# A change to a kernel

A Trainium2 kernel in raw Bass. Each change is traced through the code before it is run; then its result is given, and at the end why.

## The kernel

This version passes the check below. Parts that the changes do not touch are left out, as marked.

~~~python
from contextlib import ExitStack
import concourse.bass as bass
from concourse import mybir
F32 = mybir.dt.float32
BF16 = mybir.dt.bfloat16
I32 = mybir.dt.int32
U32 = mybir.dt.uint32
ALU = mybir.AluOpType
ACT = mybir.ActivationFunctionType
AX = mybir.AxisListType
RMAX = bass.bass_isa.ReduceOp.max
B, T, C = 32, 100, 128
H, D = 16, 8
S = 1444
E, TOPK = 8, 2
G = 4
NG = B // G
GT = G * T
Q4 = 4
NQ = H // Q4
# ... lines 21 to 27 stand in the diff
ROWS = SLOTS * 16
UNITS = 2
UC = 4 * 2 * T
KC = (482, 482, 480)
NU = KT * UNITS
SS = 3
# ... lines 34 to 41 stand in the diff
    return LAST if t == KT - 1 else 128
def build(nc, xT, xn, ctxT, Wrkvg, brkvg, mix, WoT, vec_c, bias_t, dec_in, eta_in,
          Wq, Wk, Wv, Wxo, gate_wT, gate_b, dec_all_in, headsel_in, w1, w2, w3, b12, b3, ident_in, iota_in, out):
    with ExitStack() as ctx:
        def sb(name, shape, dt=F32):
# ... lines 47 to 62 stand in the diff
        vecc = sb("vecc", [C, 4])
        bias_s = sb("bias_s", [T, 4, C])
        dec = sb("dec", [128, Q4])
# ... lines 66 to 73 left out
        x1 = sb("x1", [T, B + 1, C])
        dec_all = sb("dec_all", [1, 2, H])
# ... lines 76 to 83 stand in the diff
        def view(off, n, dt=F32, rows=128):
            v = arena[0:rows, off:off + n]
            if dt != F32:
                v = v.bitcast(dt)
            return v
        at = [0]
        def carve(n):
            o = at[0]
            at[0] += n
            assert at[0] <= ARENA, at[0]
            return o
# ... lines 95 to 99 left out
        state = [view(carve(256), 256) for _ in range(2)]
        decayed = view(carve(256), 256)
# ... lines 102 to 106 left out
        at[0] = over_wkv
# ... lines 108 to 112 left out
        at[0] = stage2
        kst0 = carve(PAIRS * S // 2)
        kres = view(carve(KC[0]), KC[0])
        kpart = view(carve(3 * S // 2), 3 * S // 2, dt=BF16).rearrange("p (s n) -> p s n", s=3)
        over_k = at[0]
        ctx_s = [view(carve(S), S) for _ in range(2)]
# ... lines 119 to 125 stand in the diff
        attnT = view(carve(T), T)
        at[0] = kst0
# ... lines 128 to 133 stand in the diff
        osum = [per_batch(view(carve(G * C), G * C, rows=T)) for _ in range(2)]
        attT = [view(carve(GT), GT) for _ in range(2)]
# ... lines 136 to 140 left out
        at[0] = 0
# ... lines 142 to 150 left out
        at[0] = stage2
# ... lines 152 to 158 left out
        ps = ctx.enter_context(nc.psum_tensor("ps", [128, 8, 512], F32))
        wrkvg_in = sem("wrkvg_in")
        consts_in = sem("consts_in")
# ... lines 162 to 165 left out
        proj_done = sem("proj_done")
        bias_done = sem("bias_done")
        sig_done = sem("sig_done")
        gated = sem("gated")
# ... lines 170 to 173 left out
        rkv_out = [sem(f"rkv_out{i}") for i in range(2)]
        rkv_in = sem("rkv_in")
        chain = sem("chain")
        step_ss = sem("step_ss")
        step_n = sem("step_n")
# ... lines 179 to 184 stand in the diff
        wkv_out = sem("wkv_out")
# ... lines 186 to 197 left out
        qpart_ready = sem("qpart_ready")
# ... lines 199 to 205 stand in the diff
        score1 = sem("score1")
# ... lines 207 to 209 left out
        scored = sem("scored")
# ... lines 211 to 216 left out
        kbound_ready = sem("kbound_ready")
# ... lines 218 to 224 left out
        cw_ready = sem("cw_ready")
# ... lines 226 to 232 left out
        h3_posted = sem("h3_posted")
# ... lines 234 to 240 stand in the diff
        var3 = sem("var3")
# ... lines 242 to 244 left out
        def passed(eng):
            eng.sem_inc(waits_passed, 1)
        def chained(eng, sm, base):
            n = [0]
            def link(ins):
                n[0] += 1
                ins.then_inc(sm, 1)
                eng.wait_ge(sm, base + n[0])
# ... lines 253 to 255 left out
        def _(sp):
            def load_x(g):
                sp.dma_start(xg[g % 2][:, :, 1:T + 1], xT[:, g * G:(g + 1) * G, :]).then_inc(xg_in[g % 2], 16)
# ... lines 259 to 270 stand in the diff
            def redistribute(g):
                sp.wait_ge(rkv_out[g % 2], 16 * (g // 2) + 32)
# ... lines 273 to 280 left out
            for g in range(NG):
                if g + 3 < NG:
                    sp.wait_ge(proj_done, g + 1 + 2)
                    load_x(g + 3)
                sp.wait_ge(rkv_ready, g + 1)
                sp.dma_start(rkv_d[g * G:(g + 1) * G].rearrange("b t n -> t b n"),
                             rkv_nat[g % 2][:, :, :]).then_inc(rkv_out[g % 2], 16)
# ... lines 288 to 303 stand in the diff
            def move_q(src, u):
                for s in range(SLOTS):
                    for e in range(2):
# ... lines 307 to 317 stand in the diff
                sp.dma_start(xin[u][:, :, :], xn[bass.ds(g * G, G)].rearrange("b t n -> t b n")
# ... lines 319 to 342 left out
            for u in range(2):
                sp.wait_ge(q_out[u], 16 * (NG // 2 + 1))
            for dst, src in zip(wexp, (w1, w2, w3)):
# ... lines 346 to 366 stand in the diff
                    sp.wait_ge(out_ready, g + 1)
                    passed(sp)
                    sp.dma_start(out[bass.ds(g * G, G)].rearrange("b t n -> t b n"), fin[u][:, :, :]
                                 ).then_inc(out_stored[u], 16)
            for u in range(2):
                sp.wait_ge(out_stored[u], 16 * (NG // 2 + 1))
        @block.tensor
        def _(pe):
# ... lines 375 to 386 stand in the diff
                    g = gg * 2 + u
                    pe.wait_ge(xg_in[u], 16 * (gg + 1))
                    pe.wait_ge(bias_done, g + 1)
                    for b in range(G):
                        o = ps[0:T, 4 * u + b, :]
# ... lines 392 to 404 stand in the diff
                    last = nc.tensor.transpose(ps[:, u, b * T:(b + 1) * T], natw[u][:, b, :], ident[0:T, 0:T])
# ... lines 406 to 426 left out
            def bound():
                return nc.tensor.matmul(ps[0:1, 7, 0:H], kbound[:], headsel[:], start=True, stop=True)
# ... lines 429 to 450 left out
            def pv_unit(b, u, n):
                if n == 0:
                    pe.wait_ge(acc_copied, b + 1)
                pe.wait_ge(exp_done, NU * (b + 1) + n + 1)
                if n >= NU - 2:
                    passed(pe)
                pv(u, n, n % SS, n // 2).then_inc(pv_done, 1)
# ... lines 458 to 470 stand in the diff
                elif name == "attn":
                    last = nc.tensor.transpose(ps[:, 7, 0:T], attn[:, :, :], ident[0:T, 0:T])
                else:
                    last = nc.tensor.matmul(ps[0:T, 7, 0:C], attnT[:, :], wxo_s[:], start=True, stop=True)
                last.then_inc(chore_posted, 1)
            def attention(b, u):
                pe.wait_ge(flag_ready, b + 1)
# ... lines 478 to 483 stand in the diff
                    for n in range(NU):
                        if n < SS:
                            pe.wait_ge(exp_done, NU * (b + 1) - SS + n + 1)
                        else:
                            pe.wait_ge(score1_read, NU * b + n - SS + 1)
# ... lines 489 to 512 left out
            pe.wait_ge(stage2_set, 1)
# ... lines 514 to 519 stand in the diff
                attention(2 * i + 1, 1)
            for n in (NU - 2, NU - 1):
# ... lines 522 to 545 left out
            def weighted_bias(g, u, part):
                if part == 0:
                    pe.wait_ge(cw_ready, g + 1)
                    for b in range(G):
                        last = nc.tensor.transpose(ps[0:E, 0, b * T:(b + 1) * T], cw[u][:, b, :], ident[0:T, 0:T])
                    last.then_inc(cwT_posted, 1)
                else:
                    pe.wait_ge(cwT_ready, g + 1)
                    passed(pe)
                    for b in range(G):
                        last = nc.tensor.matmul(ps[0:T, 1, b * C:(b + 1) * C], cwT[u][:, b * T:(b + 1) * T],
                                                b3_s[:, :], start=True, stop=True)
                    last.then_inc(base_posted, 1)
# ... lines 559 to 573 left out
            def experts(g, u, last):
                for e in range(E + 2):
                    if e < E:
                        layer1(g, u, e)
                    if 1 <= e <= E:
# ... lines 579 to 586 stand in the diff
                        logits(g + 1, 1 - u)
# ... lines 588 to 596 left out
        def _(act):
# ... lines 598 to 603 left out
            with act.Fori(0, NG // 2) as gg:
                for u in range(2):
                    g = gg * 2 + u
                    act.wait_ge(bias_done, g + 3)
                    nc.scalar.activation(kv_sq[:, :, :], nat[u][:, :, C:3 * C], ACT.Square).then_inc(kv_squared, 1)
                    act.wait_ge(gated, g + 1)
                    act.wait_ge(rkv_out[u], 8 * (g - u) + 16)
                    nc.scalar.activation(rkv_nat[u][:, :, 0:C], nat[u][:, :, 0:C], ACT.Sigmoid).then_inc(sig_done, 1)
# ... lines 612 to 617 stand in the diff
                with act.Fori(0, T) as t:
# ... lines 619 to 640 stand in the diff
            def scaled_wkv(g, u):
                act.wait_ge(wkvT_posted, g + 1)
                nc.scalar.activation(attT[u][:, :], ps[:, u, 0:GT], ACT.Identity, scale=vecc[:, 0:1],
                                     bias=vecc[:, 1:2]).then_inc(attT_ready, 1)
# ... lines 645 to 662 left out
            def exps(b, u):
# ... lines 664 to 666 left out
                with act.If(flag):
                    for n in range(NU):
# ... lines 669 to 671 left out
                        nc.scalar.activation(pexp[n % SS][0:m, :], dif[n % 2][0:m, :], ACT.Exp,
                                             scale=float(D) ** -0.5).then_inc(exp_done, 1)
                with act.Else():
                    for n in range(NU):
# ... lines 676 to 678 left out
                        nc.scalar.activation(pexp[n % SS][0:m, :].rearrange("p (a n) -> p a n", a=2),
                                             ps[0:m, 2 * (n % SS):2 * (n % SS) + 2, 0:400], ACT.Exp,
                                             scale=float(D) ** -0.5).then_inc(exp_done, 1)
# ... lines 682 to 684 left out
            def std(o):
                nc.scalar.activation(sm3[:, o + 40:o + 44],
                                     sm3[:, o + 32:o + 40].rearrange("p (h n) -> p h n", n=2)[:, :, 1],
                                     ACT.Sqrt, bias=eps_s[0:T]).then_inc(std3, 1)
# ... lines 689 to 691 left out
            def relus(g, u, first, last):
                for e in range(E + 1):
                    if e < E:
# ... lines 695 to 708 stand in the diff
                if not last:
                    gate_exps(g + 1, 1 - u)
            act.wait_ge(var3, 1)
# ... lines 712 to 718 left out
            act.wait_ge(var3, 2 * NG)
# ... lines 720 to 725 stand in the diff
# ... lines 726 to 728 left out
                for e in range(2):
                    nc.gpsimd.memset(vst[u][:, :, :, 16 * e + D:16 * e + D + 1], 1.0).then_inc(pool_set, 1)
# ... lines 731 to 763 left out
# ... lines 764 to 772 stand in the diff
            dve.sem_inc(exp_done, NU)
            link, n = chained(dve, chain, 0)
# ... lines 775 to 778 left out
# ... lines 779 to 785 stand in the diff
            V.tensor_tensor(w_now[:, :, :], wrkvg[:, :, :], mix_s[:].unsqueeze(2).broadcast_to([C, 4, C]),
                            ALU.mult).then_inc(mixed_w, 1)
            V.tensor_tensor(w_prev[:, :, :], wrkvg[:, :, :], mixc_s[:].unsqueeze(2).broadcast_to([C, 4, C]),
                            ALU.mult).then_inc(mixed_w, 1)
            dve.wait_ge(consts_in, 16 * 16)
            n_pre = n[0]
            n_a = 3
# ... lines 793 to 799 stand in the diff
                dve.wait_ge(kv_squared, g + 1)
                V.tensor_reduce(nrm[:, :, :], kv_sq[:, :, :].rearrange("p b (h d) -> p b h d", d=D), AX.X,
                                ALU.add).then_inc(norm2_ready, 1)
# ... lines 803 to 832 left out
            link(V.scalar_tensor_tensor(clip_test[:, 3, :], clip_test[:, 2, :], 28.0, clip_test[:, 1, :], ALU.mult,
                                        ALU.subtract))
# ... lines 835 to 848 stand in the diff
                                       ).then_inc(chore_taken, 1)
# ... lines 850 to 875 stand in the diff
                return tile[:, bass.ds(t, 1), o:o + 32].rearrange("p o (h d) -> p (o h) d", d=D)
# ... lines 877 to 946 left out
            for h in range(4):
                w = wkv[:, 1:T + 1, 8 * h:8 * h + 8]
                last = V.tensor_scalar(w, w, small[:, 64 + 2 * h:65 + 2 * h], small[:, 84 + h:85 + h],
# ... lines 950 to 958 stand in the diff
# ... lines 959 to 961 left out
                V.tensor_tensor(osum[u][:, :, :], osum[u][:, :, :], xin[u][:, :, :], ALU.add).then_inc(x_added, 1)
# ... lines 963 to 990 left out
            def x1_group(g, u, base, split):
                link, n = chained(dve, chain, base)
                mix_in(link, g, u)
                if split:
# ... lines 995 to 1001 stand in the diff
            with dve.Fori(0, NG // 2 - 1) as gg:
# ... lines 1003 to 1005 left out
            base2 = base_c + (NG - 1) * n_c
# ... lines 1007 to 1013 stand in the diff
                dve.wait_ge(chain, base + 1)
                if not isinstance(b, int):
                    dve.wait_ge(amax_ready, b)
                V.tensor_scalar(flags[0:1, 1 + u:2 + u], clip_test[0:1, 0, 0:1], SCORE_BOUND * float(D) ** 0.5,
                                None, ALU.is_gt).then_inc(flag_ready, 1)
                dve.wait_ge(flag_ready, b + 1)
                dve.sem_inc(chore_taken, 1)
# ... lines 1021 to 1033 left out
            def take_attn(posted):
                dve.wait_ge(chore_posted, posted)
                V.tensor_copy(attnT[:, :], ps[:, 7, 0:T]).then_inc(chore_taken, 1)
            def take_out(b, posted):
                dve.wait_ge(chore_posted, posted)
                xb = x1[:, bass.ds(b, 1), :].rearrange("p o n -> p (o n)")
# ... lines 1040 to 1054 stand in the diff
                    take_attn(posted)
                else:
                    take_out(b, posted)
            def attention(b, u, base):
# ... lines 1059 to 1062 left out
                with dve.If(flag):
                    for n in range(NU):
                        un, m = n % 2, rows_of(n // 2)
                        dve.wait_ge(score1, NU * b + n + 1)
                        src = ps[0:m, 2 * (n % SS):2 * (n % SS) + 2, 0:400]
                        dst = rmax[0:m, un * UC:(un + 1) * UC].rearrange("p (a n) -> p a n", a=2)
# ... lines 1069 to 1076 left out
                    for n in range(NU):
                        un, m = n % 2, rows_of(n // 2)
                        dve.wait_ge(scored, NU * b + n + 1)
                        dve.wait_ge(exp_done, NU * (b + 1) + n - 1)
                        V.tensor_tensor(dif[un][0:m, :].rearrange("p (a n) -> p a n", a=2),
# ... lines 1082 to 1098 stand in the diff
            base2 += B * n_b
# ... lines 1100 to 1170 left out
            n_pro = 12
# ... lines 1172 to 1183 stand in the diff
                        dve.wait_ge(h3_used, g * E + e + 2)
# ... lines 1185 to 1188 left out
                    if e in OWN:
# ... lines 1190 to 1195 stand in the diff
                        prepare(link, g + 1, 1 - u, NEXT[e], 2 * g + 2)
                dve.wait_ge(h3_used, g * E + E + 2)
                stats(link, lambda b: x2[u][:, b, :], POST)
                if not last_one:
                    assert n[0] == n_3 - first, n
# ... lines 1201 to 1207 stand in the diff
            assert n[0] == n_pro, n
# ... lines 1209 to 1217 left out
def kernel(**inputs):
# ... lines 1219 to 1222 left out
    A, X, F = "L0_attn_", "L0_xattn_", "L0_ffn_"
# ... lines 1224 to 1258 left out
~~~

## The check

Each version is built for the chip and then run in the instruction-level simulator with its race detector on. The run must end, and the outputs must be finite and agree with the reference within bounds. A version can fail by a data race, a semaphore race, a deadlock, NaN or inf, wrong values, a read of memory that it has not written, or a refusal by the build. The simulator fills memory that was never written with NaN and refuses most reads of bytes that still belong to an earlier tile.

## Change 1, to the kernel above

~~~diff
--- before.py
+++ after.py
@@ -21,7 +21,7 @@
 KT = (S + 127) // 128
 LAST = S - (KT - 1) * 128
 PAIRS = H // 2
-ARENA = 38800
+ARENA = 41900
 SLOTS = 6
 K_PART = (0, 0, 0, 1, 1, 2)
 Q_PART = (0, 1, 2, 0, 1, 0)
@@ -34,8 +34,8 @@
 MAXN = (D ** 0.5) * 2.0
 SCORE_BOUND = 64.0
 STEPS = 5
-CHORES = ((1, "k0"), (5, "k1"), (9, "k2"), (11, "v0"), (14, "bound"), (15, "v1"), (17, "v2"), (19, "sums"),
-          (21, "attn"), (22, "out"))
+CHORES = ((1, "k0"), (5, "k1"), (9, "k2"), (17, "bound"), (19, "sums"), (21, "attn"), (23, "out"))
+SPREADS = ((11, "v0"), (12, "v1"), (13, "v2"))
 NCH = len(CHORES)
 CHORE = {name: i for i, (_, name) in enumerate(CHORES)}
 def rows_of(t):
@@ -47,16 +47,15 @@
             return ctx.enter_context(nc.sbuf_tensor(name, shape, dt))
         def sem(name):
             return ctx.enter_context(nc.semaphore(name))
+        v_d = nc.dram_tensor("v_d", (B, 128, KT * C), F32).ap()
         rkv_d = nc.dram_tensor("rkv_d", (B, T, 3 * C), F32).ap()
         wkv_d = nc.dram_tensor("wkv_d", (B, T, C), F32).ap()
         qparts_d = nc.dram_tensor("qparts_d", (3, C, B * T), BF16).ap()
         kparts_d = nc.dram_tensor("kparts_d", (2, 3, C, S), BF16).ap()
         ident = sb("ident", [128, 128])
         iota = sb("iota", [128, E])
-        wrkvg = sb("wrkvg", [C, 4, C])
         w_now = sb("w_now", [C, 4, C])
         w_prev = sb("w_prev", [C, 4, C])
-        b_rkvg = sb("b_rkvg", [T, 4 * C])
         mix_s = sb("mix_s", [C, 4])
         mixc_s = sb("mixc_s", [C, 4])
         wo_s = sb("wo_s", [C, C])
@@ -76,8 +75,8 @@
         clip_test = sb("clip_test", [1, 4, H])
         flags = sb("flags", [1, 4], I32)
         headsel = sb("headsel", [C, H])
-        qabs = sb("qabs", [C, B + 1])
-        kabs = sb("kabs", [C, 4])
+        qabs = sb("qabs", [C, B + 2])
+        kabs = sb("kabs", [C, 2])
         kbound = sb("kbound", [C, 1])
         gate = sb("gate", [T, B, C])
         arena = sb("arena", [128, ARENA])
@@ -119,7 +118,10 @@
         qst = [view(carve(PAIRS * T), PAIRS * T, dt=BF16, rows=ROWS).rearrange(
             "p (h e t) -> p h e t", h=PAIRS, e=2) for _ in range(2)]
         vst = [view(carve(KT * 256), KT * 256).rearrange("p (k h n) -> p k h n", k=KT, h=PAIRS) for _ in range(2)]
+        over_pexp = at[0]
         pexp = [view(carve(UC), UC) for _ in range(SS)]
+        vbuf = [view(carve(KT * C), KT * C) for _ in range(2)]
+        over_acc = at[0]
         acc_s = view(carve(4 * T), 4 * T)
         rden = view(carve(H), H, rows=T)
         attn = view(carve(C), C, rows=T).rearrange("p (h d) -> p h d", h=H)
@@ -128,6 +130,8 @@
         rkv_nat = [per_batch(view(carve(G * 3 * C), G * 3 * C, rows=T)) for _ in range(2)]
         nat = [per_batch(view(carve(G * 512), G * 512, rows=T)) for _ in range(2)]
         assert at[0] <= over_k
+        b_rkvg = view(over_pexp, 4 * C, rows=T)
+        wrkvg = view(over_acc, 4 * C).rearrange("p (w n) -> p w n", w=4)
         at[0] = 0
         natw = [per_batch(view(carve(G * C), G * C, rows=T)) for _ in range(2)]
         xin = [per_batch(view(carve(G * C), G * C, rows=T)) for _ in range(2)]
@@ -179,6 +183,12 @@
         recur = sem("recur")
         act_recur = sem("act_recur")
         rprod_ready = sem("rprod_ready")
+        vbuf_set = sem("vbuf_set")
+        v_posted = sem("v_posted")
+        v_copied = sem("v_copied")
+        v_out = [sem(f"v_out{i}") for i in range(2)]
+        v_in = [sem(f"v_in{i}") for i in range(2)]
+        v_spread = sem("v_spread")
         clip_sig = sem("clip_sig")
         clip_flag = sem("clip_flag")
         wkv_ready = sem("wkv_ready")
@@ -199,7 +209,7 @@
         q_out = [sem(f"q_out{i}") for i in range(2)]
         ctx_in = [sem(f"ctx_in{i}") for i in range(2)]
         kpart_ready = sem("kpart_ready")
-        kpart_out = sem("kpart_out")
+        kpart_out = [sem(f"kpart_out{i}") for i in range(3)]
         kst_in = [sem(f"kst_in{i}") for i in range(2)]
         chore_posted = sem("chore_posted")
         chore_taken = sem("chore_taken")
@@ -234,7 +244,7 @@
         h3_used = sem("h3_used")
         out_stored = [sem(f"out_stored{i}") for i in range(2)]
         PRE, POST = 0, 64
-        PRO = 7
+        PRO = 8
         out_ready = sem("out_ready")
         waits_passed = sem("waits_passed")
         ch3 = sem("ch3")
@@ -259,12 +269,13 @@
             def load_ctx(b, u):
                 sp.dma_start(ctx_s[u][:, :], ctxT[bass.ds(b, 1)].rearrange("o c n -> (o c) n")
                              ).then_inc(ctx_in[u], 16)
-            for dst, src in ((wrkvg, Wrkvg), (mix_s, mix)):
-                sp.dma_start(dst[:], src).then_inc(wrkvg_in, 16)
+            for dst, src in ((wrkvg, Wrkvg), (mix_s[:], mix)):
+                sp.dma_start(dst, src).then_inc(wrkvg_in, 16)
             sp.wait_ge(xg_zero, 1)
             load_x(0)
             load_x(1)
-            for dst, src in ((b_rkvg, brkvg), (ident, ident_in), (iota, iota_in), (wo_s, WoT), (vecc, vec_c), (bias_s, bias_t), (dec, dec_in),
+            sp.dma_start(b_rkvg, brkvg).then_inc(consts_in, 16)
+            for dst, src in ((ident, ident_in), (iota, iota_in), (wo_s, WoT), (vecc, vec_c), (bias_s, bias_t), (dec, dec_in),
                              (root_eta, eta_in), (wq_s, Wq), (wk_s, Wk), (wv_s, Wv), (wxo_s, Wxo), (gw_s, gate_wT),
                              (gb_s, gate_b), (dec_all, dec_all_in), (headsel, headsel_in)):
                 sp.dma_start(dst[:], src).then_inc(consts_in, 16)
@@ -288,16 +299,18 @@
                 if g:
                     redistribute(g - 1)
             redistribute(NG - 1)
-            def move_k(b, u):
+            def store_k(b, u):
                 o = 0
                 for i, w in enumerate(KC):
                     sp.wait_ge(kpart_ready, b * 3 + i + 1)
                     passed(sp)
                     sp.dma_start(kparts_d[u, :, :, o:o + w].rearrange("s c n -> c s n"), kpart[:, :, o:o + w]
-                                 ).then_inc(kpart_out, 16)
+                                 ).then_inc(kpart_out[i], 16)
                     o += w
-                sp.wait_ge(kpart_out, 16 * 3 * (b + 1))
-                passed(sp)
+            def stack_k(b, u):
+                for i in range(3):
+                    sp.wait_ge(kpart_out[i], 16 * (b + 1))
+                    passed(sp)
                 for s in range(SLOTS):
                     sp.dma_start(kst[u][16 * s:16 * s + 16, :, :],
                                  kparts_d[u, K_PART[s]].rearrange("(h p) n -> p h n", p=16)).then_inc(kst_in[u], 16)
@@ -307,11 +320,33 @@
                         sp.dma_start(qst[u][16 * s + 8 * e:16 * s + 8 * e + 8, :, e, :],
                                      qparts_d[Q_PART[s], :, bass.ds(src * T, T)].rearrange(
                                          "(h e p) n -> e p h n", e=2, p=8)[e]).then_inc(kst_in[u], 16)
-            move_k(0, 0)
+            def load_v(b, u):
+                sp.dma_start(vbuf[u][:, :], v_d[bass.ds(b, 1)].rearrange("o p n -> (o p) n")).then_inc(v_in[u], 16)
+            def v_moves(b, u, nxt):
+                sp.wait_ge(v_posted, b + 1)
+                passed(sp)
+                load_ctx(nxt, u)
+                sp.wait_ge(v_copied, b + 1 + 2)
+                passed(sp)
+                sp.dma_start(v_d[bass.ds(b, 1)].rearrange("o p n -> (o p) n"), vbuf[u][:, :]).then_inc(v_out[u], 16)
+            sp.wait_ge(chore_posted, 3)
+            v_moves(0, 0, 2)
+            v_moves(1, 1, 3)
+            store_k(0, 0)
+            stack_k(0, 0)
+            with sp.Fori(1, B // 2 - 1) as i:
+                v_moves(2 * i, 0, 2 * i + 2)
+                v_moves(2 * i + 1, 1, 2 * i + 3)
+            v_moves(B - 2, 0, 2)
+            v_moves(B - 1, 1, 1)
+            for u in range(2):
+                sp.wait_ge(v_out[u], 8 * B + 16)
+                load_v(u, u)
             sp.wait_ge(wkv_ready, 1)
             for q in range(NQ):
                 sp.dma_start(wkv_d[:, :, 32 * q:32 * q + 32], wkv[32 * q:32 * q + 32, 1:T + 1, :]).then_inc(wkv_out, 16)
             sp.wait_ge(wkv_out, 16 * NQ)
+            store_k(1, 1)
             def load_group(g, u):
                 sp.dma_start(natw[u][:, :, :], wkv_d[bass.ds(g * G, G)].rearrange("b t n -> t b n")
                              ).then_inc(natw_in[u], 16)
@@ -346,21 +381,30 @@
                 sp.dma_start(dst[:, :, :], src.rearrange("e d o -> d e o")).then_inc(experts_in, 16)
             sp.dma_start(b12_s[:, :, :], b12).then_inc(experts_in, 16)
             sp.dma_start(b3_s[:, :], b3).then_inc(experts_in, 16)
-            def around(b, u, nxt, src):
-                if nxt is not None:
+            def around(b, u, next_ctx, next_v, last):
+                if next_ctx is not None:
                     sp.wait_ge(chore_posted, PRO + NCH * b)
                     passed(sp)
-                    load_ctx(nxt, u)
-                sp.wait_ge(scored, NU * b + 1)
-                passed(sp)
-                move_q(src, 1 - u)
-                move_k(b + 1, 1 - u)
-            with sp.Fori(0, B // 2 - 1) as i:
-                around(2 * i, 0, 2 * i + 2, 2 * i + 1)
-                around(2 * i + 1, 1, 2 * i + 3, 2 * i + 2)
-            around(B - 2, 0, 0, B - 1)
-            around(B - 1, 1, None, 0)
-            sp.wait_ge(kst_in[0], 16 * 3 * SLOTS * (B // 2 + 1))
+                    load_ctx(next_ctx, 1 - u)
+                if next_v is not None:
+                    sp.wait_ge(v_spread, b + 1)
+                    passed(sp)
+                    load_v(next_v, u)
+                if not last:
+                    sp.wait_ge(scored, NU * b + 1)
+                    passed(sp)
+                    move_q(b + 1, 1 - u)
+                    stack_k(b + 1, 1 - u)
+                store_k(b + 2, u)
+            with sp.Fori(0, B // 2 - 2) as i:
+                around(2 * i, 0, 2 * i + 3, 2 * i + 2, False)
+                around(2 * i + 1, 1, 2 * i + 4, 2 * i + 3, False)
+            around(B - 4, 0, B - 1, B - 2, False)
+            around(B - 3, 1, 0, B - 1, False)
+            around(B - 2, 0, 0, 0, False)
+            around(B - 1, 1, None, None, True)
+            for i in range(3):
+                sp.wait_ge(kpart_out[i], 16 * (B + 2))
             with sp.Fori(0, NG // 2) as gg:
                 for u in range(2):
                     g = gg * 2 + u
@@ -375,12 +419,14 @@
             def project_k(u, i):
                 o = sum(KC[:i])
                 return nc.tensor.matmul(ps[:, 7, 0:KC[i]], wk_s[:], ctx_s[u][:, o:o + KC[i]], start=True, stop=True)
-            def project_v(u, i):
-                for t in range(4 * i, 4 * i + 4):
+            def project_v(b, u):
+                pe.wait_ge(ctx_in[u], 8 * (b - u) + 16)
+                pe.wait_ge(v_copied, b + 1)
+                for t in range(KT):
                     m = rows_of(t)
-                    last = nc.tensor.matmul(ps[0:m, 7, t % 4 * C:(t % 4 + 1) * C],
+                    last = nc.tensor.matmul(ps[0:m, 3 * u + t // 4, t % 4 * C:(t % 4 + 1) * C],
                                             ctx_s[u][:, t * 128:t * 128 + m], wv_s[:], start=True, stop=True)
-                return last
+                last.then_inc(v_posted, 1)
             pe.wait_ge(mixed_w, 2)
             with pe.Fori(0, NG // 2) as gg:
                 for u in range(2):
@@ -392,13 +438,22 @@
                         nc.tensor.matmul(o, xg[u][:, b, 1:T + 1], w_now[:, :, :], start=True, stop=False)
                         last = nc.tensor.matmul(o, xg[u][:, b, 0:T], w_prev[:, :, :], start=False, stop=True)
                     last.then_inc(proj_done, 1)
+            pe.wait_ge(bias_done, NG + 2)
             pe.wait_ge(ctx_in[0], 16)
-            for i, name in enumerate(("k0", "k1", "k2", "v0", "v1", "v2")):
+            for i in range(3):
                 if i:
                     pe.wait_ge(chore_taken, i)
-                else:
-                    pe.wait_ge(bias_done, NG + 2)
-                (project_k if name[0] == "k" else project_v)(0, int(name[1])).then_inc(chore_posted, 1)
+                project_k(0, i).then_inc(chore_posted, 1)
+                if i < 2:
+                    project_v(i, i)
+            with pe.Fori(1, B // 2) as i:
+                project_v(2 * i, 0)
+                project_v(2 * i + 1, 1)
+            pe.wait_ge(v_copied, B + 2)
+            pe.wait_ge(ctx_in[1], 8 * B + 16)
+            for i in range(3):
+                pe.wait_ge(chore_taken, 3 + i)
+                project_k(1, i).then_inc(chore_posted, 1)
             def output_projection(g, u):
                 pe.wait_ge(natw_in[u], 16 * (g - u) + 32)
                 for b in range(G):
@@ -458,13 +513,12 @@
             def chore(b, u, name):
                 c = CHORE[name]
                 pe.wait_ge(chore_taken, PRO + NCH * b + c)
-                if name[0] in "kv":
-                    i = int(name[1])
+                if name[0] == "k":
                     if name == "k0":
-                        pe.wait_ge(ctx_in[1 - u], 8 * (b + 1 - (1 - u)) + 16)
-                    last = (project_k if name[0] == "k" else project_v)(1 - u, i)
+                        pe.wait_ge(ctx_in[u], 8 * (b + u) + 8 * B + 16)
+                    last = project_k(u, int(name[1]))
                 elif name == "bound":
-                    pe.wait_ge(kbound_ready, b + 2)
+                    pe.wait_ge(kbound_ready, b + 3)
                     last = bound()
                 elif name == "sums":
                     last = sums()
@@ -478,6 +532,7 @@
                 passed(pe)
                 flag = pe.value_load(flags[0:1, 1 + u:2 + u], min_val=0, max_val=1)
                 pe.wait_ge(kst_in[u], (8 * (b - u) + 16) * 3 * SLOTS)
+                pe.wait_ge(v_spread, b + 1)
                 with pe.If(flag):
                     for n in (NU - 2, NU - 1):
                         pv_unit(b - 1, 1 - u, n)
@@ -514,6 +569,8 @@
             pe.wait_ge(kbound_ready, 1)
             for n in range(2):
                 pv(1, n, 1, 0)
+            bound().then_inc(chore_posted, 1)
+            pe.wait_ge(kbound_ready, 2)
             bound().then_inc(chore_posted, 1)
             with pe.Fori(0, B // 2) as i:
                 attention(2 * i, 0)
@@ -579,8 +636,8 @@
                         layer2(g, u, e - 1)
                     if e >= 2:
                         layer3(g, u, e - 2)
-                    if e in (1, 3):
-                        weighted_bias(g, u, e // 2)
+                    if e in (2, 5):
+                        weighted_bias(g, u, e // 5)
                     if e == 6 and not last:
                         transposed(g + 1, 1 - u)
                     if e == 7 and not last:
@@ -612,6 +669,17 @@
                     nc.scalar.activation(gsig[:, :, :], nat[u][:, :, 3 * C:4 * C], ACT.Sigmoid).then_inc(sig_done, 1)
                     act.wait_ge(norm2_ready, g + 1)
                     nc.scalar.activation(nrm[:, :, :], nrm[:, :, :], ACT.Sqrt).then_inc(norm_ready, 1)
+            def copy_v(b, u, part):
+                if part == 0:
+                    act.wait_ge(v_posted, b + 1)
+                    act.wait_ge(v_out[u], 8 * (b - u) + 16)
+                if part < 2:
+                    nc.scalar.activation(vbuf[u][:, 512 * part:512 * part + 512], ps[:, 3 * u + part, :], ACT.Copy)
+                else:
+                    nc.scalar.activation(vbuf[u][:, 1024:1408], ps[:, 3 * u + 2, 0:384], ACT.Copy)
+                    nc.scalar.activation(vbuf[u][0:LAST, 1408:1536], ps[0:LAST, 3 * u + 2, 384:512], ACT.Copy
+                                         ).then_inc(v_copied, 1)
+            act.wait_ge(vbuf_set, 1)
             act.wait_ge(clip_flag, 1)
             may_clip = act.value_load(flags[0:1, 0:1], min_val=0, max_val=1)
             with act.If(may_clip):
@@ -619,22 +687,31 @@
                     act.wait_ge(step_ss, t + 1)
                     nc.scalar.activation(small[:, 8:12], small[:, 4:8], ACT.Sqrt, scale=1.0 / MAXN ** 2
                                          ).then_inc(step_n, 1)
+                with act.Fori(0, B // 2) as i:
+                    for u in range(2):
+                        for part in range(3):
+                            copy_v(2 * i + u, u, part)
             with act.Else():
                 def minus_v(t, u):
                     nc.scalar.activation(prod[u][:, :, :, D], rkv[:, bass.ds(t, 1), 64:96].rearrange(
                         "p o (h d) -> p (o h) d", d=D), ACT.Copy, scale=-1.0).then_inc(act_recur, 1)
                 act.wait_ge(recur, 1)
                 minus_v(0, 0)
-                with act.Fori(0, T // 2) as i:
-                    for u in range(2):
-                        t = 2 * i + u
-                        act.wait_ge(recur, t * STEPS + 1)
-                        for h in range(Q4):
-                            last = nc.scalar.activation(decayed[:, 64 * h:64 * h + 64],
-                                                        state[u][:, 64 * h:64 * h + 64], ACT.Copy,
-                                                        scale=dec[:, h:h + 1])
-                        last.then_inc(act_recur, 1)
-                        minus_v(t + 1, 1 - u)
+                def decay(t, u):
+                    act.wait_ge(recur, t * STEPS + 1)
+                    for h in range(Q4):
+                        last = nc.scalar.activation(decayed[:, 64 * h:64 * h + 64],
+                                                    state[u][:, 64 * h:64 * h + 64], ACT.Copy,
+                                                    scale=dec[:, h:h + 1])
+                    last.then_inc(act_recur, 1)
+                    minus_v(t + 1, 1 - u)
+                assert 3 * B <= T and T % 2 == 0
+                with act.Fori(0, B // 2) as i:
+                    for k in range(6):
+                        decay(6 * i + k, k % 2)
+                        copy_v(2 * i + k // 3, k // 3, k % 3)
+                for t in range(3 * B, T):
+                    decay(t, t % 2)
             act.wait_ge(var_ready, 1)
             nc.scalar.activation(small[:, 80:84], small[:, 64:72].rearrange("p (h n) -> p h n", n=2)[:, :, 1],
                                  ACT.Sqrt, bias=eps_s[:]).then_inc(std_ready, 1)
@@ -695,14 +772,14 @@
                         act.wait_ge(h1_posted, g * E + e + 1)
                         nc.scalar.activation(h1[e % 2][:, :], ps[:, 2 + e % 2, 0:GT], ACT.Relu,
                                              bias=b12_s[:, 0, e:e + 1]).then_inc(h1_ready, 1)
-                    if e == 0 and not first:
-                        act.wait_ge(var3, 2 * g + 1)
-                        std(POST)
                     if e >= 1:
                         act.wait_ge(h2_posted, g * E + e)
                         act.wait_ge(h3_posted, g * E + e - 2 + 2)
                         nc.scalar.activation(h2[(e - 1) % 2][:, :], ps[:, 4 + (e - 1) % 2, 0:GT], ACT.Relu,
                                              bias=b12_s[:, 1, e - 1:e]).then_inc(h2_ready, 1)
+                    if e == 2 and not first:
+                        act.wait_ge(var3, 2 * g + 1)
+                        std(POST)
                     if e == 3 and not last:
                         act.wait_ge(var3, 2 * g + 2)
                         std(PRE)
@@ -720,6 +797,9 @@
             std(POST)
         @block.gpsimd
         def _(pool):
+            for u in range(2):
+                last = nc.gpsimd.memset(vbuf[u][:, (KT - 1) * C:KT * C], 0.0)
+            last.then_inc(vbuf_set, 1)
             n = 0
             for u in range(2):
                 nc.gpsimd.memset(qst[u][:, :, :, :], 0.0).then_inc(pool_set, 1)
@@ -764,9 +844,9 @@
         @block.vector
         def _(dve):
             V = nc.vector
-            for freed in (proj_done, bias_done, bias_done, gated):
+            for freed in (proj_done, bias_done, bias_done, gated, v_copied, v_copied):
                 dve.sem_inc(freed, 1)
-            for stored in (*rkv_out, *q_out, *out_stored):
+            for stored in (*rkv_out, *v_out, *q_out, *out_stored):
                 dve.sem_inc(stored, 16)
             for freed in (pv_done, amax_ready, rprod_ready):
                 dve.sem_inc(freed, 1)
@@ -779,7 +859,7 @@
             link(V.memset(rkv[:, T:T + 1, :], 0.0))
             link(V.memset(rprod[:, :], 0.0))
             link(V.memset(x1[:, 0, :], 0.0))
-            link(V.memset(qabs[:, B:B + 1], 0.0))
+            link(V.memset(qabs[:, B:B + 2], 0.0))
             link(V.memset(state[0][:, :], 0.0))
             dve.wait_ge(wrkvg_in, 16 * 2)
             link(V.tensor_scalar(mixc_s[:], mix_s[:], -1.0, 1.0, ALU.mult, ALU.add))
@@ -793,7 +873,7 @@
             def add_bias(g, u):
                 dve.wait_ge(proj_done, g + 2)
                 V.tensor_tensor(nat[u][:, :, :], ps[0:T, 4 * u:4 * u + 4, :],
-                                b_rkvg[:].unsqueeze(1).broadcast_to([T, G, 512]), ALU.add).then_inc(bias_done, 1)
+                                b_rkvg.unsqueeze(1).broadcast_to([T, G, 512]), ALU.add).then_inc(bias_done, 1)
             def finish(g, u):
                 link, n = chained(dve, chain, g * n_a + n_pre)
                 kv8 = nat[u][:, :, C:3 * C].rearrange("p b (h d) -> p b h d", d=D)
@@ -835,14 +915,17 @@
             link(V.tensor_reduce(clip_test[:, 0, 0:1], clip_test[:, 3, :], AX.X, ALU.min))
             V.tensor_scalar(flags[0:1, 0:1], clip_test[:, 0, 0:1], 0.0, None, ALU.is_lt).then_inc(clip_flag, 1)
             n_pre += NG * n_a + n[0]
-            n_k, n_bound, n_sums = 3, 1, 2
+            n_k, n_bound, n_sums = 2, 1, 2
             def take_k(b, i, posted, base):
                 link, n = chained(dve, chain, base)
                 o, w = sum(KC[:i]), KC[i]
+                first = isinstance(b, int) and b == 0
+                if i or not first:
+                    dve.wait_ge(kpart_ready, 3 * b + i)
                 p = ps[:, 7, 0:w]
                 hi, mid, lo = (kpart[:, j, o:o + w] for j in range(3))
-                if not isinstance(b, int):
-                    dve.wait_ge(kpart_out, 16 * (3 * b + i - 2))
+                if not first:
+                    dve.wait_ge(kpart_out[i], 16 * b)
                 dve.wait_ge(chore_posted, posted)
                 link(V.tensor_scalar(hi, p, vecc[:, 3:4], None, ALU.add))
                 V.scalar_tensor_tensor(kres[:, 0:w], p, vecc[:, 3:4], hi, ALU.add, ALU.subtract
@@ -850,26 +933,28 @@
                 dve.wait_ge(chore_taken, posted)
                 link(V.tensor_copy(mid, kres[:, 0:w]))
                 V.tensor_tensor(lo, kres[:, 0:w], mid, ALU.subtract).then_inc(kpart_ready, 1)
-                link(V.tensor_reduce(kabs[:, i:i + 1], hi, AX.X, ALU.max, apply_absolute_value=True))
                 assert n[0] == n_k
-                if i == 2:
-                    V.tensor_reduce(kabs[:, 3:4], kabs[:, 0:3], AX.X, ALU.max).then_inc(chain, 1)
-                    dve.wait_ge(chain, base + n_k + 1)
-            def bound_scores(b):
-                V.tensor_tensor(kbound[:], kabs[:, 3:4], qabs[:, bass.ds(b, 1)], ALU.mult).then_inc(kbound_ready, 1)
-            def take_v(b, u, i, posted):
-                dve.wait_ge(chore_posted, posted)
+            def k_max(u, base):
+                V.tensor_reduce(kabs[:, u:u + 1], kpart[:, 0, :], AX.X, ALU.max, apply_absolute_value=True
+                                ).then_inc(chain, 1)
+                dve.wait_ge(chain, base + 3 * n_k + 1)
+            def bound_scores(b, u):
+                V.tensor_tensor(kbound[:], kabs[:, u:u + 1], qabs[:, bass.ds(b, 1)], ALU.mult
+                                ).then_inc(kbound_ready, 1)
+            def spread_v(b, u, i):
+                dve.wait_ge(v_in[u], 8 * (b - u) + 16)
                 if not isinstance(b, int):
                     dve.wait_ge(pv_done, NU * (b - 1) + 4)
                 dst = vst[u].rearrange("p k h (e n) -> p (k h e) n", e=2)
-                src = ps[:, 7, :].rearrange("p (k n) -> p k n", n=D)
+                src = vbuf[u][:, :].rearrange("p (k n) -> p k n", n=D)
                 if i < 2:
-                    V.tensor_copy(dst[:, 64 * i:64 * i + 64, 0:D], src).then_inc(chore_taken, 1)
+                    V.tensor_copy(dst[:, 64 * i:64 * i + 64, 0:D], src[:, 64 * i:64 * i + 64, :])
                 else:
-                    V.tensor_copy(dst[:, 128:176, 0:D], src[:, 0:48, :])
-                    V.tensor_copy(dst[0:LAST, 176:192, 0:D], src[0:LAST, 48:64, :]).then_inc(chore_taken, 1)
+                    V.tensor_copy(dst[:, 128:176, 0:D], src[:, 128:176, :])
+                    V.tensor_copy(dst[0:LAST, 176:192, 0:D], src[0:LAST, 176:192, :]).then_inc(v_spread, 1)
             for i in range(3):
                 take_k(0, i, i + 1, n_pre + n_k * i)
+            k_max(0, n_pre)
             n_pre += 3 * n_k + 1
             dve.wait_ge(rkv_in, 16 * NQ * NG)
             def vec_of(tile, t, o):
@@ -950,9 +1035,14 @@
                                        ALU.subtract, ALU.mult)
             last.then_inc(wkv_ready, 1)
             n_norm = n[0]
+            base_c = n_pre + n_norm
+            for i in range(3):
+                take_k(1, i, 4 + i, base_c + n_k * i)
+            k_max(1, base_c)
+            base_c += 3 * n_k + 1
             dve.wait_ge(stage2_set, 1)
             for i in range(3):
-                take_v(0, 0, i, 4 + i)
+                spread_v(0, 0, i)
             n_mix, n_split = 4, 3
             def mix_in(link, g, u):
                 dve.wait_ge(o_posted, g + 1)
@@ -995,7 +1085,6 @@
                     split_q(link, g - 1, 1 - u)
                 normalise_x1(link, g, u)
                 assert n[0] == n_mix + split * n_split, n
-            base_c = n_pre + n_norm
             x1_group(0, 0, base_c, False)
             base_c += n_mix
             n_c = n_mix + n_split
@@ -1007,7 +1096,6 @@
             link, n = chained(dve, chain, base2)
             split_q(link, NG - 1, 1)
             base2 += n[0]
-            bound_scores(0)
             def take_bound(b, u, posted, base):
                 dve.wait_ge(chore_posted, posted)
                 V.tensor_reduce(clip_test[0:1, 0, 0:1], ps[0:1, 7, 0:H], AX.X, ALU.max).then_inc(chain, 1)
@@ -1040,15 +1128,17 @@
                 V.tensor_tensor(xb, ps[0:T, 7, 0:C], xb, ALU.add).then_inc(chore_taken, 1)
             n_b = 3 * n_k + 1 + n_bound + n_sums
             def chore(b, u, name, base):
+                if name[0] == "v":
+                    spread_v(b + 1, 1 - u, int(name[1]))
+                    return
                 posted = PRO + NCH * b + CHORE[name] + 1
                 if name[0] == "k":
-                    take_k(b + 1, int(name[1]), posted, base + n_k * int(name[1]))
+                    take_k(b + 2, int(name[1]), posted, base + n_k * int(name[1]))
                     if name == "k2":
-                        bound_scores(b + 1)
+                        k_max(u, base)
+                        bound_scores(b + 2, u)
                 elif name == "bound":
-                    take_bound(b + 1, 1 - u, posted, base + 3 * n_k + 1)
-                elif name[0] == "v":
-                    take_v(b + 1, 1 - u, int(name[1]), posted)
+                    take_bound(b + 2, u, posted, base + 3 * n_k + 1)
                 elif name == "sums":
                     take_sums(posted, base + 3 * n_k + 1 + n_bound)
                 elif name == "attn":
@@ -1082,17 +1172,19 @@
                                         ps[0:m, 2 * (n % SS):2 * (n % SS) + 2, 0:400],
                                         amax[0:m, un * UC:(un + 1) * UC].rearrange("p (a n) -> p a n", a=2),
                                         ALU.subtract).then_inc(dif_ready, 1)
-                        for at, name in CHORES:
+                        for at, name in sorted(CHORES + SPREADS):
                             if at == n:
                                 chore(b, u, name, base)
                 with dve.Else():
                     dve.sem_inc(score1_read, NU)
                     dve.sem_inc(rmax_ready, 1)
                     dve.sem_inc(dif_ready, NU)
-                    for _, name in CHORES:
+                    for _, name in sorted(CHORES + SPREADS):
                         chore(b, u, name, base)
-            take_bound(0, 0, 7, base2)
-            base2 += n_bound
+            for b in range(2):
+                bound_scores(b, b)
+                take_bound(b, b, PRO - 1 + b, base2)
+                base2 += n_bound
             with dve.Fori(0, B // 2) as i:
                 attention(2 * i, 0, i * (2 * n_b) + base2)
                 attention(2 * i + 1, 1, i * (2 * n_b) + base2 + n_b)
@@ -1172,12 +1264,11 @@
             def write_out(link, g, u, done):
                 dve.wait_ge(out_stored[u], 8 * (g - u) + 16)
                 normalise(link, lambda b: x2[u][:, b, :], fin[u], POST, done).then_inc(out_ready, 1)
-            OWN = {0: 5, 1: 6}
+            OWN = {1: 5, 3: 6}
             NEXT = {0: 0, 2: 1, 4: 2, 5: 3, 7: 4}
             def group(g, u, base, first, last_one):
                 link, n = chained(dve, ch3, base)
-                if not first:
-                    write_out(link, g - 1, 1 - u, 2 * g + 1)
+                dve.wait_ge(cw_ready, g + 1)
                 for e in range(E):
                     dve.wait_ge(h3_posted, g * E + e + 1 + 2)
                     if e:
@@ -1190,6 +1281,8 @@
                         if OWN[e] == 6:
                             dve.wait_ge(h3_used, g * E + e + 3)
                         prepare(link, g, u, OWN[e], 0)
+                    if e == 1 and not first:
+                        write_out(link, g - 1, 1 - u, 2 * g + 1)
                     if e in NEXT and not last_one:
                         if NEXT[e] == 1 and not first:
                             dve.wait_ge(out_ready, g)
@@ -1201,7 +1294,8 @@
             for freed in (h1_ready, h3_used, h3_posted):
                 dve.sem_inc(freed, 2)
             dve.wait_ge(experts_in, 16 * 5)
-            dve.wait_ge(kst_in[0], 16 * 3 * SLOTS * (B // 2 + 1))
+            for i in range(3):
+                dve.wait_ge(kpart_out[i], 16 * (B + 2))
             link, n = chained(dve, ch3, 0)
             for part in range(5):
                 prepare(link, 0, 0, part, 1)
~~~

### Trace

1. Hunks in order.
- ARENA 38800 to 41900. CHORES loses v0-v2 (NCH 7) and SPREADS is new.
- DRAM v_d is new. wrkvg and b_rkvg become arena views, qabs is [C, B+2], kabs is [C, 2].
- vbuf[2] sits after pexp. Semaphores v_*, vbuf_set and kpart_out[3] are new, and PRO is 8.
- SP: store_k and stack_k are split, v_moves, load_v and around are new or rewritten.
- PE: project_v uses banks 3u..3u+2 in its own loop, and k of batch 1 and a second bound join the prologue. weighted_bias moves to e = 2, 5.
- ACT: copy_v is woven into the decay loop, std(POST) moves to e = 2.
- Pool zeroes the tail of vbuf.
- DVE: n_k is 2; k_max and spread_v are new; k and bound run two batches ahead. write_out moves to e = 1, OWN to {1:5, 3:6}.

2. Space. vbuf adds 2·12·128 = 3072 floats, and 38800+3072 = 41872 fits ARENA. Per partition in floats: arena 41900, x1 4224, gate 4096, w_now and w_prev 1024, bias_s 512, ident 128, wo/wq/wk/wv/wxo 640, small ones about 200. That is about 52720 floats, or 210,900 bytes. The Trainium skill's SBUF page gives about 208 KiB usable, 212,992 bytes. About 2 KiB remain for root_eta, whose shape is left out, and padding. It fits if root_eta is small.

3. Overlays. b_rkvg takes 512 of the 800 floats of pexp[0]. Its last read is add_bias, and the first exp comes far later behind DVE. wrkvg takes 512 floats over acc_s, rden and attn; its readers are w_now and w_prev. Could an early Pool memset touch them? The leftover units are 22%3 = 1 and 23%3 = 2, and the prologue pv uses slot 1, so pexp[0] needs no seed. The Pool lines are left out. consts_in is still 1+15 = 16 DMAs.

4. V production. v_copied starts at 2. project_v(b) waits for b+1, so copies through b-2 are done and banks 3u.. are free. Before the first one, `pe.wait_ge(bias_done, NG + 2)` ends all use of banks 0-7. ACT reads columns 0:384 on all rows and 384:512 on rows 0:36, exactly what is written. Each product has start=True and stop=True, so the bit clearing in a shared bank harms no sum. Rows 36.. of vbuf columns 1408:1536 come from the Pool memset. Only the second memset increments vbuf_set; each Q7 core takes instructions in order, so its completion on all cores covers the first.

5. ACT loop. t = 6i+k for i < 16 covers 0..95, then 96..99 are unrolled; parity is k%2. The last minus_v reads row 100, which exists. copy_v(2i+k//3, k//3, k%3) visits each part once. Can ACT stall DVE for ever? copy_v(2) needs v_posted 3 and v_out[0] 32. SP stores batch 0 after v_copied 3, then loops; PE needs ctx_in[0] 32, loaded by v_moves(0). SP's store_k(0) needs only kpart_ready 3, given before the recurrence. No cycle. The clip branch copies after its loop, while SP and PE only wait for it.

6. ctx counts. Each slot gets its initial load (line left out) and 16 more: 16+256 = 272. PE's k(1) waits ctx_in[1] at 8·32+16 = 272, and v_moves(31,1,1) brought batch 1. Chore k0 at b=0: ctx_in[0] 272, batch 2. At b=1: 8·2+272 = 288, from around(0) loading 3. At b=31: 528 = 272+16·16. At b=30: 512 = 272+15·16. Slot 1-u is overwritten after chore_posted 8+7b, when all products of b-1 are complete.

7. v_out and v_in. v_out ends at 16+256 = 272, the value waited before load_v. Loads into vbuf[u] wait for v_spread b+1, posted by the last spread of b. At b=31 spread_v(32,0) waits v_in[0] 272 = 17 loads, the last from around(30). Each semaphore has one DMA in flight, meeting the Trainium skill's warning on shared DMA semaphores. PE's `pe.wait_ge(v_spread, b + 1)` guards vst, and `NU * (b - 1) + 4` with b+1 passed in keeps the old release point.

8. K pipeline. take_k(b) waits kpart_out[i] 16b, i.e. stores 0..b-1. stack_k(b+1) waits 16(b+2), stores 0..b+1, the last from around(b-1). store_k(b+2) overwrites kparts_d[u], read by stack_k(b); its kpart_ready follows chore k0, which PE posts after its kst_in[u] wait. For the last around, which has no scored wait, the same chain closes it. Final wait 16(B+2): stores 0..33, 34 in all.

9. Counts. chain: k uses 2 each, k_max 1, bound 1, sums 2: n_b = 10, offsets 0-6, 7, 8. chore_posted: 3+3+1+1 = 8 = PRO. take_bound posts 7 and 8. kbound_ready is 2 before attention, b+3 in it. The second bound overwrites bank 7 only after kbound_ready 2, which DVE gives after its chain wait on the first reduce. qabs column 33 exists and is zeroed.

10. Flags. Attention b now rewrites its own slot for b+2. Are all readers past? Pool: `amax_ready` ≥ b+2, which with the initial 1 includes attention b. PE posts the bound after its load. ACT: PE's unit 17 waits exp_done 24(b+1)+15, past ACT's load of b. DVE has loaded its own. It closes for both branches.

11. Progress inside attention. DVE at n=9 gives kbound before PE's bound at 17. sums 19, attn 21, out 23 need DVE only two units back, and NU is 24. In Else, spread v0 needs pv_done 24b+4, which PE reaches before bound.

12. Experts. PE part 0 at e=2 precedes layer3(1), so DVE's part 5 after expert 1 can finish; part 1 at e=5 precedes DVE's part 6 after expert 3. ACT does h2 of expert 1 before std(POST), so DVE reaches write_out and std arrives. x2[1-u] is still unread when prepare part 0 runs at e=0; the guard `if NEXT[e] == 1` on out_ready shows that part 1, at e=2, is the writer. Bank 1 is read at DVE e=3, while logits(g+1) should await part 2 at e=4; that body is left out.

13. No fault is found. The riskiest new access is the same-slot flag rewrite, closed by `dve.wait_ge(amax_ready, b)` and PE's posting at unit 17. Residual doubt lies in space, unseen Pool memsets and prepare. The forecast is a pass.

Verdict before the run: it passes the check (chance of passing: 80 in 100).

### Result

The version passed the check.

## Why change 1 passed

A near version failed with a data race:

~~~text
RaceCondition: Single-core race (core 0)
WRITE(arena) without proper synchronization with prior op READ(arena) which is PE instruction #78, but this WRITE is only synchronized with PE instructions through #77. The current op is SDMA packets on HWDGE queue of SP (qSPDynamicHW) engines 0,1,2,3,4,5,6,7,8,9,10,11,12,13,14,15 (#68 on engine 0).
Prior Instruction I-753 :  PE Matmult wait:S[chore_taken]>=1 out=[dt.float32@ps_set+3584:[[4096, 128], [1, 482]]] in=[dt.float32@arena_set+23818:[[41900, 128], [1, 482]], dt.float32@wk_s_set:[[128, 128], [1, 128]]] start_tensor_calc=True stop_tensor_calc=True tile_size=(128, 128) tile_position=(0, 0)  update:S[chore_posted]++1
[cut]
~~~

From that version to this one (the hunks that bear on the fault; 21 others are left out):

~~~diff
--- before.py
+++ after.py
@@ -328,7 +330,9 @@
                 passed(sp)
                 sp.dma_start(v_d[bass.ds(b, 1)].rearrange("o p n -> (o p) n"), vbuf[u][:, :]).then_inc(v_out[u], 16)
+            sp.wait_ge(chore_posted, 3)
             v_moves(0, 0, 2)
             v_moves(1, 1, 3)
-            move_k(0, 0)
+            store_k(0, 0)
+            stack_k(0, 0)
             with sp.Fori(1, B // 2 - 1) as i:
                 v_moves(2 * i, 0, 2 * i + 2)
~~~

The easiest place to break is the reuse of `ctx_s[0]` at the start. PE issues k0, `project_v(0, 0)`, k1, `project_v(1, 1)`, k2, and all three k products of batch 0 read `ctx_s[0]`. SP's `v_moves(0, 0, 2)` waits for `v_posted` 1 and then loads batch 2 into that buffer. `v_posted` 1 proves only that k0 and the first v projection are complete. k1 still waits for `chore_taken` 1, and k2 for 2.

The line that holds it is `sp.wait_ge(chore_posted, 3)`: the third increment comes from k2, and the Trainium skill's TensorE page says matmuls start and complete in program order.

The near version lacks the line. Its message names I-753, a Matmult of width 482 waiting `chore_taken` >= 1, which is k1; the SP write is ordered only through PE #77, the last product of `project_v(0, 0)`. The write is likely `load_ctx(2, 0)`. The rule comes from message and code: a DMA that overwrites a matmul's operand must wait for an increment that shows the last matmul reading it complete. The new wait cannot close a cycle, since `take_k(0, i)` needs no store.

On a chip. No chip run of this version is shown, and a pass in the simulator leaves that open.

The trace in hindsight. The forecast was right, but no step closed the risk that the near run shows. Step 6 counted the `ctx_in` loads and cleared the overwrite only in `around`; step 5 followed `v_moves` without asking whether k1 and k2 had finished with `ctx_s[0]`, and step 4 checked only the banks and `vbuf`. `sp.wait_ge(chore_posted, 3)` is never quoted. Step 13 ranked the flag rewrite as riskiest instead.

Steps 2 and 3 rested on the left-out shape of `root_eta` and the Pool memsets, step 10 on left-out PE, ACT and Pool lines, and step 12 on an inference about `prepare` and the left-out `logits`. The pass settles those doubts for the simulator, on the paths that ran.

To carry over. When a buffer gains a second kind of reader and its reload is keyed to that reader's semaphore, list every reader still to be issued on the engine and check that the reload waits for the last one. Do this for the prologue apart from the steady loop.
